# A change to a kernel

A Trainium2 kernel in raw Bass. Each change is traced through the code before it is run; then its result is given, and at the end why.

## The inputs

The reference program's inputs, by name, type and shape:

~~~text
x: float32 [4, 512, 512]
ctx_1024: float32 [4, 512, 256]
g_xattn: float32 [2]
g_ffn: float32 [2]
L0_xattn_in_proj_w: float32 [512, 256]
L0_xattn_conv_w: float32 [512, 4]
L0_xattn_conv_b: float32 [512]
L0_xattn_x_proj_w: float32 [48, 512]
L0_xattn_dt_proj_w: float32 [512, 16]
L0_xattn_dt_proj_b: float32 [512]
L0_xattn_A_log: float32 [512, 16]
L0_xattn_D: float32 [512]
L0_ffn_gate_weight: float32 [16, 512]
L0_ffn_expert_bias: float32 [16]
L0_ffn_gate_proj: float32 [16, 256, 512]
L0_ffn_up_proj: float32 [16, 256, 512]
L0_ffn_down_proj: float32 [16, 512, 256]
L0_ffn_shared_gate: float32 [256, 512]
L0_ffn_shared_up: float32 [256, 512]
L0_ffn_shared_down: float32 [512, 256]
L1_xattn_in_proj_w: float32 [512, 256]
L1_xattn_conv_w: float32 [512, 1, 4]
L1_xattn_conv_b: float32 [512]
L1_xattn_x_proj_w: float32 [48, 512]
L1_xattn_dt_proj_w: float32 [512, 16]
L1_xattn_dt_proj_b: float32 [512]
L1_xattn_A_log: float32 [512, 16]
L1_xattn_D: float32 [512]
L1_ffn_base_w: float32 [512, 512]
L1_ffn_base_b: float32 [512]
L1_ffn_router_w: float32 [8, 512]
L1_ffn_router_b: float32 [8]
L1_ffn_lora_A: float32 [8, 512, 16]
L1_ffn_lora_B: float32 [8, 16, 512]
~~~

## The kernel

This version passes the check below. Parts that the changes do not touch are left out, as marked.

~~~python
from contextlib import ExitStack
import concourse.bass as bass
from concourse import mybir
F32 = mybir.dt.float32
I32 = mybir.dt.int32
U32 = mybir.dt.uint32
ALU = mybir.AluOpType
ACT = mybir.ActivationFunctionType
AX = mybir.AxisListType
P = 128
NB, L, D = 4, 512, 512
DM, NS, DR, DC = 256, 16, 16, 4
ET, QT, KC = D // P, L // P, DM // P
NT = NB * QT
NE, TOPK, NGRP, GKEEP, SCALING = 16, 4, 4, 2, 2.5
GSZ = NE // NGRP
INNER = 256
# ... lines 18 to 24 stand in the diff
EPS = 1e-5
CHC = DC + 3 + NS
C_CB, C_DB, C_D, C_A = DC, DC + 1, DC + 2, DC + 3
STAGES = 2 * NB
HS = 2 * NS
BODY = 4
# ... lines 31 to 37 stand in the diff
    with ExitStack() as ctx:
        def sb(name, shape, dt=F32):
            return ctx.enter_context(nc.sbuf_tensor(name, shape, dt))
        def sem(name):
            return ctx.enter_context(nc.semaphore(name))
        X = sb("x_res", [P, NT, D])
        Y = sb("y_scan", [P, NB, ET, L])
        DEL = sb("delta", [P, 2, ET, L])
        DU = sb("du", [P, 2, ET, L])
        DA = sb("decay", [P, 2, 2, L])
        W = sb("state", [P, 4, 2, L])
        BC = sb("bc_rows", [P, 4, 2, L])
        SW = sb("softplus_tmp", [P, ET, L])
        ZS = sb("z_gate", [P, QT, D])
        YSB = sb("expert_out", [P, RT, D])
        HB = sb("hidden", [P, 2, 2 * TILE])
        MW = sb("expert_w", [P, 2, WPK])
        CTX = sb("ctx_t", [P, KC, L])
        INW = sb("in_w", [P, KC, D])
        XPW = sb("xproj_w", [P, 2, ET, DR + 2 * NS])
        DTW = sb("dt_w", [DR + 2 * NS, D])
        CH = sb("chan", [P, 2, ET, CHC])
        AN = sb("neg_a", [P, 2, ET, NS])
        XDBL = sb("x_dbl", [DR + 2 * NS, L])
        ID = sb("ident", [P, P])
        US = sb("upper", [P, P])
        ON = sb("ones", [P, P])
# ... lines 65 to 67 left out
        TG = sb("tanh_gates", [P, 4])
# ... lines 69 to 71 left out
        RS = sb("rstd", [P, QT])
        NBI = sb("neg_mean_rstd", [P, QT])
        SC = sb("scores", [P, QT, NE])
        RK = sb("rank", [P, NT, NE])
        CW = sb("route_w", [P, NT, NE])
        SEL = sb("selected", [P, NT, NE])
# ... lines 78 to 84 stand in the diff
        XN, XNT = Y[:, 2], Y[:, 3]
        XS = ZS[:, 0:RT]
        XST = flat(ZS[:, RT:QT]).rearrange("p (k r) -> p k r", k=ET)
        HT = HB[:, :, :].rearrange("p s (i r) -> p s i r", i=IT)
        T1, T2 = flat(ZS[:, 0:2]), flat(ZS[:, 2:4])
        GK = [W[:, 0:2].rearrange("p a b n -> p (a b) n"), W[:, 2:4].rearrange("p a b n -> p (a b) n"),
              DA[:, :, :, :].rearrange("p a b n -> p (a b) n"),
              MW[:, 1, 0:QT * D].rearrange("p (q n) -> p q n", q=QT)]
# ... lines 93 to 99 stand in the diff
        XN1, XNT1 = [DEL[:, 0], DEL[:, 1]], [DU[:, 0], DU[:, 1]]
        MID, MIDT = BC[:, 0, 0:1].rearrange("p a (q n) -> p (a q) n", q=QT), BC[:, 1, 0]
        PS = ctx.enter_context(nc.psum_tensor("banks", [P, 8, 512], F32))
        PRE = [PS[:, 4], PS[:, 5]]
        AUX = [PS[:, 6], PS[:, 7]]
# ... lines 105 to 111 stand in the diff
        xn_t = xn_d.rearrange("(b q p) n -> b p q n", p=P, q=QT)
# ... lines 113 to 116 left out
        ld_inw, ld_dtw, ld_ffn1 = sem("ld_inw"), sem("ld_dtw"), sem("ld_ffn1")
        ctx_in, bc_stored = sem("ctx_in"), sem("bc_stored")
        bc_in = [sem(f"bc_in{u}") for u in range(BODY)]
        xn_stored, zero_filled = sem("xn_stored"), sem("zero_filled")
        staged = [sem(f"staged{i}") for i in range(2)]
        scattered = [sem(f"scattered{i}") for i in range(2)]
        tw_in = [sem(f"tw_in{i}") for i in range(2)]
        xs_in, ys_stored, out_stored = sem("xs_in"), sem("ys_stored"), sem("out_stored")
        gathered = [sem(f"gathered{q}") for q in range(QT)]
        masks, zeroed, a_ready, tg_ready, counts = sem("masks"), sem("zeroed"), sem("a_ready"), sem("tg_ready"), sem("counts")
# ... lines 127 to 133 stand in the diff
        var_ready, std_step, std_ready, zn_ready, zs_ready = sem("var_ready"), sem("std_step"), sem("std_ready"), sem("zn_ready"), sem("zs_ready")
        yg_done, yt_done, xacc = sem("yg_done"), sem("yt_done"), sem("xacc")
        xn_ready, xnt_done, xnt_ready = sem("xn_ready"), sem("xnt_done"), sem("xnt_ready")
        router_done, sc_ready, ranked = sem("router_done"), sem("sc_ready"), sem("ranked")
        counted, counts_read, slots_ready = sem("counted"), sem("counts_read"), sem("slots_ready")
        shgu_done, shsil_ready, shh_ready, shdown_done, shacc = (
            sem("shgu_done"), sem("shsil_ready"), sem("shh_ready"), sem("shdown_done"), sem("shacc"))
        xt_done, xst_ready, gu_done, sil_ready, h_ready = (
            sem("xt_done"), sem("xst_ready"), sem("gu_done"), sem("sil_ready"), sem("h_ready"))
        hg_ready, y_done, yev, dve_step = sem("hg_ready"), sem("y_done"), sem("yev"), sem("dve_step")
# ... lines 144 to 149 stand in the diff
            return s % 2 if s < NB else s - NB
        def shared_banks(b, it):
            return PRE if b == NB - 1 and it == 0 else AUX
# ... lines 153 to 160 left out
        def _(sp):
# ... lines 162 to 175 left out
            def load_bc(s, i, u):
# ... lines 177 to 179 left out
                sp.dma_start(BC[:, u, :, :], src.rearrange("a c l -> (a c) l").partition_broadcast(P)
                             ).then_inc(bc_in[u], 16)
            def scan_loads(s, turn):
# ... lines 183 to 190 stand in the diff
                                  min_val=0, max_val=NE - 1)
                sp.dma_start(MW[:, slot, :], t["moe_w"][bass.ds(e, 1), :, :].rearrange("a p n -> p (a n)")
                             ).then_inc(tw_in[slot], 16)
            def load_tile_x(j):
                sp.wait_ge(xt_done, j)
                src = xs_t[bass.ds(j, 1)] if not isinstance(j, int) else xs_t[j:j + 1]
# ... lines 197 to 206 stand in the diff
            load_layer_dt(0)
            for layer in range(2):
                sp.dma_start(CH[:, layer], t[f"chan{layer}"].rearrange("(e p) n -> p e n", p=P)).then_inc(ld_chan, 16)
# ... lines 210 to 220 left out
            for s in range(FIRST_B):
# ... lines 222 to 228 left out
                if s < NB:
# ... lines 230 to 240 stand in the diff
            sp.wait_ge(xnt_done, QT * NB)
# ... lines 242 to 251 left out
            for i in range(2):
                sp.wait_ge(scattered[i], 16 * 2 * QT * TOPK)
            load_tile_x(0)
# ... lines 255 to 269 stand in the diff
                    load_bc(s, 0, u)
                with sp.Fori(0, TURNS - 1) as i:
                    tile_turn(s, i, False)
# ... lines 273 to 285 stand in the diff
            sp.wait_ge(out_stored, 16 * NB)
        @block.gpsimd
        def _(pool):
# ... lines 289 to 321 left out
            for s in range(FIRST_B):
# ... lines 323 to 326 left out
                for c in range(HPT):
# ... lines 328 to 330 left out
                    if c == 5:
# ... lines 332 to 338 stand in the diff
                    for k in range(TOPK):
# ... lines 340 to 342 left out
            for s in range(FIRST_B, STAGES):
# ... lines 344 to 346 left out
                for c in range(HPT):
                    mul_c(s, TURNS - 1, c)
                    if s + 1 < STAGES:
                        if c == 3:
                            step_round(s + 1)
                        if c == 4:
# ... lines 353 to 358 stand in the diff
                b, q = g // QT, g % QT
                if b:
                    pool.wait_ge(combined, TOPK * QT * (b - 1) + (TOPK - 1) * QT + q + 1)
                for k in range(TOPK):
# ... lines 363 to 368 stand in the diff
                sl = s % 2
                if s >= 2:
# ... lines 371 to 377 stand in the diff
                nc.scalar.activation(flat(DU[:, s % 2]), flat(DU[:, s % 2]), ACT.Silu).then_inc(u_ready, 1)
# ... lines 379 to 386 left out
            def step_abs(s, pair):
                if 2 <= s < NB + 2:
                    act.wait_ge(yt_done, QT * (s - 1))
                elif s == NB + 2:
                    act.wait_ge(scattered[0], 16 * 2 * QT * TOPK)
                elif s == NB + 3:
                    act.wait_ge(shgu_done, IT * NB)
# ... lines 394 to 401 stand in the diff
            def step_log(s):
                act.wait_ge(corr_ready, s + 1)
                nc.scalar.activation(flat(DEL[:, s % 2]), flat(DEL[:, s % 2]), ACT.Ln, bias=1.0).then_inc(ln_ready, 1)
# ... lines 405 to 411 left out
            def z_gate(f):
                act.wait_ge(zn_ready, 2 * f + 1)
                b = f % NB
                for q in range(QT):
                    ins = nc.scalar.activation(ZS[:, q, :], X[:, b * QT + q, :], ACT.Silu, bias=NBI[:, q:q + 1],
                                               scale=RS[:, q:q + 1])
                ins.then_inc(zs_ready, 1)
            def norm(f, xn):
                act.wait_ge(zn_ready, 2 * f + 2)
                if 0 < f < NB:
                    act.wait_ge(xn_stored, 16 * f)
                for q in range(QT):
                    nc.scalar.activation(xn[:, q, :], X[:, (f % NB) * QT + q, :], ACT.Identity, bias=NBI[:, q:q + 1],
                                         scale=RS[:, q:q + 1]).then_inc(xn_ready, 1)
# ... lines 426 to 442 left out
            def norm_t(f, xnt, ks):
                for k in ks:
                    act.wait_ge(xnt_done, ET * f + k + 1)
                    if 0 < f < NB:
                        act.wait_ge(shgu_done, IT * f)
                    nc.scalar.activation(xnt[:, k, :], AUX[k % 2], ACT.Copy).then_inc(xnt_ready, 1)
# ... lines 449 to 457 left out
            def tile_rows(j):
                act.wait_ge(xt_done, j + 1)
                if not isinstance(j, int) or j:
                    act.wait_ge(gu_done, j * 2)
                nc.scalar.activation(flat(XST), flat(XT), ACT.Copy).then_inc(xst_ready, 1)
            def tile_tanh(j, u, it):
                act.wait_ge(gu_done, j * 2 + it + 1)
                act.wait_ge(y_done, j * 2 + (PRE_Y - 2))
                nc.scalar.activation(HT[:, u % 2, it, :], PS[:, it, 0:TILE], ACT.Tanh, scale=0.5).then_inc(sil_ready, 1)
            def tile_out(j):
                act.wait_ge(ys_stored, j * 16 + PRE_YS)
                for r in range(RT):
                    act.wait_ge(y_done, j * 2 + (r + 1 + PRE_Y))
                    nc.scalar.activation(YSB[:, r, :], PS[:, 2 + r], ACT.Copy).then_inc(yev, 1)
# ... lines 472 to 493 left out
            for s in range(FIRST_B):
                f, p, g = s - 1, s + 1, s - 2
                act.wait_ge(delta_ready, s + 1)
                for c in range(HPT):
                    decay(s, 0, c)
                    if c == 1:
# ... lines 500 to 505 stand in the diff
                if s < NB:
                    with act.Fori(1, TURNS - 1) as i:
                        for c in range(HPT):
                            decay(s, i, c)
                turn = TURNS - 1 if s < NB else 1
# ... lines 511 to 528 stand in the diff
                        if s < NB:
# ... lines 530 to 532 left out
                            rstd_exp(2 * s)
# ... lines 534 to 541 stand in the diff
                for c in range(HPT):
                    decay(NB, i, c)
            act.wait_ge(w_free, HS * FIRST_B + PRE_W)
            nc.scalar.activation(flat(Y[:, 0]), flat(PS[:, 0:4]), ACT.Copy).then_inc(y4_ready, 1)
            tile_rows(0)
            def tile_turn(s, i, prep):
                for u in range(BODY):
# ... lines 549 to 560 stand in the diff
                        conv_silu(s + 1)
                    if prep == 2 and u < 2:
# ... lines 563 to 567 left out
                    if prep == 2 and u == 3:
                        seed(s + 1)
# ... lines 570 to 580 stand in the diff
                    rstd(2 * f)
# ... lines 582 to 596 left out
        def _(pe):
            def in_proj(s, pair):
                pe.wait_ge(ctx_in, 16 * (s + 1))
                pe.wait_ge(ld_inw, 16 * (lay(s) + 1))
# ... lines 601 to 610 stand in the diff
                pe.wait_ge(u_ready, s + 1)
                pe.wait_ge(ld_proj, 32)
                for et in range(ET):
                    mm = nc.tensor.matmul(PRE[0][0:DR + 2 * NS, :], XPW[:, lay(s), et, :], DU[:, s % 2, et, :],
                                          start=(et == 0), stop=(et == ET - 1))
                mm.then_inc(xproj_done, 1)
            def dt_proj(s, pair):
# ... lines 618 to 626 stand in the diff
                for et in range(ET):
                    nc.tensor.matmul(PS[:, et], ID[:, :], Y[:, yslot(s), et, :], start=True, stop=True)
            def sum_state(s, i, c):
                pe.wait_ge(mulc_done, i * HPT + (HS * s + c + 1 + PRE_MULC))
                for m in range(2):
                    mm = nc.tensor.matmul(PS[:, 2 * (c % 2) + m], ID[:, :], W[:, c % 4, m, :],
                                          start=False, stop=True, skip_group_check=True)
                mm.then_inc(w_free, 1)
            def y_transposes(f, y, lts):
                pe.wait_ge(yg_done, f + 1)
                for lt in lts:
                    if lt >= 2:
                        pe.wait_ge(xacc, QT * f + lt - 1)
                    for et in range(ET):
                        mm = nc.tensor.transpose(AUX[lt % 2][:, et * P:(et + 1) * P], y[:, et, lt * P:(lt + 1) * P], ID[:, :])
                    mm.then_inc(yt_done, 1)
            def norm_transposes(f, xn, ks):
                pe.wait_ge(xn_ready, QT * (f + 1))
                for k in ks:
                    if k >= 2:
                        pe.wait_ge(xnt_ready, ET * f + k - 1)
                    for q in range(QT):
                        mm = nc.tensor.transpose(AUX[k % 2][:, q * P:(q + 1) * P], xn[:, q, k * P:(k + 1) * P], ID[:, :])
                    mm.then_inc(xnt_done, 1)
# ... lines 651 to 657 left out
            def shared_in(b, it):
                pe.wait_ge(ld_shared, 16)
                if b == NB - 1 and it == 0:
                    pe.wait_ge(dt_read, ET * (NB + 2))
                elif b == NB - 1:
                    pe.wait_ge(counts_read, 1)
                elif it:
                    pe.wait_ge(shh_ready, IT * b + it)
                else:
                    pe.wait_ge(sc_ready, b + 1)
                for g in range(2):
                    for k in range(ET):
                        at = g * WGU + k * INNER + it * P
                        mm = nc.tensor.matmul(shared_banks(b, it)[g], MW[:, 0, at:at + P], XNT[:, k, :], start=(k == 0), stop=(k == ET - 1))
                mm.then_inc(shgu_done, 1)
# ... lines 673 to 680 left out
            def tile_transposes(j):
                pe.wait_ge(xs_in, j * 16 + 16)
                if not isinstance(j, int) or j:
                    pe.wait_ge(xst_ready, j)
                for k in range(ET):
                    for r in range(RT):
                        mm = nc.tensor.transpose(XT[:, k, r * P:(r + 1) * P], XS[:, r, k * P:(k + 1) * P], ID[:, :])
                mm.then_inc(xt_done, 1)
            def tile_in(j, u, half):
                pe.wait_ge(tw_in[u % 2], half * 16 + 16)
                pe.wait_ge(xst_ready, j + 1)
                for it in range(IT):
                    pe.wait_ge(h_ready, j * 2 + (it - 1 + PRE_H))
                    for g in range(2):
                        for k in range(ET):
                            at = g * WGU + k * INNER + it * P
                            mm = nc.tensor.matmul(PS[:, it, g * TILE:(g + 1) * TILE], MW[:, u % 2, at:at + P], XST[:, k, :],
# ... lines 698 to 711 stand in the diff
            for pair in range(2):
                in_proj(0, pair)
# ... lines 714 to 717 left out
            for s in range(FIRST_B):
                f, p, g = s - 1, s + 1, s - 2
# ... lines 720 to 734 stand in the diff
                        pe.wait_ge(xacc, QT * (f + 1))
# ... lines 736 to 741 left out
                turn = TURNS - 1 if s < NB else 1
# ... lines 743 to 760 stand in the diff
                        in_proj(p + 1, 0)
# ... lines 762 to 771 left out
            pe.wait_ge(shacc, QT * NB)
            tile_transposes(0)
            pe.wait_ge(y4_ready, 1)
# ... lines 775 to 782 stand in the diff
                    if prep == 1 and u == 3:
                        x_proj(s + 1)
                    if prep == 2 and u < 2:
# ... lines 786 to 813 stand in the diff
                        for k in range(ET):
# ... lines 815 to 826 stand in the diff
            def link(ins):
                steps[0] += 1
                ins.then_inc(dve_step, 1)
                dve.wait_ge(dve_step, steps[0])
            def conv(s, pair):
                sl = s % 2
                for m, j in enumerate(range(DC - 2, -1, -1)):
                    for h in range(2):
                        et, sh = 2 * pair + h, DC - 1 - j
                        if m == 0:
                            dve.wait_ge(tap_first, ET * s + et + 1)
# ... lines 838 to 844 stand in the diff
                dve.wait_ge(e_ready, 1)
                nc.vector.tensor_scalar(sw, dl, 1.0, -1.0, ALU.add, ALU.add).then_inc(w1_ready, 1)
# ... lines 847 to 870 left out
            def scan_add(f, lts, gate):
                for lt in lts:
                    dve.wait_ge(yt_done, QT * f + lt + 1)
                    xr = X[:, (f % NB) * QT + lt, :]
                    nc.vector.scalar_tensor_tensor(out=xr, in0=AUX[lt % 2], scalar=TG[:, gate:gate + 1], in1=xr, op0=ALU.mult,
                                                   op1=ALU.add).then_inc(xacc, 1)
# ... lines 877 to 890 left out
            def route(b):
# ... lines 892 to 929 left out
                nc.vector.tensor_tensor(cw, cw, tot.unsqueeze(2).to_broadcast([P, QT, NE]), ALU.mult).then_inc(ranked, 1)
            def slots():
                n2 = NT * NE
# ... lines 933 to 940 stand in the diff
                dve.wait_ge(counted, 1)
# ... lines 942 to 963 left out
                for k in range(TOPK):
                    link(nc.vector.tensor_scalar(is_k, RK[:, :, :], float(k), None, ALU.is_equal))
                    link(nc.vector.tensor_tensor(part, is_k, slot, ALU.mult))
                    link(nc.vector.reduce_sum(slk[:, k, :], part, AX.X))
# ... lines 968 to 977 stand in the diff
                u, h = c // 2, c % 2
                if h == 0:
                    dve.wait_ge(bc_in[u], i * 16 + 16 * (NS // BODY * s + 1))
                dve.wait_ge(w_free, i * (2 * BODY) + (HS * s + c + PRE_W - 3))
                nc.vector.tensor_tensor(W[:, c % 4], DU[:, s % 2, 2 * h:2 * h + 2, :], bcast2(BC[:, u, 0, :]),
                                        ALU.mult).then_inc(mulb_done, 1)
# ... lines 984 to 1001 left out
            def tile_hidden(j, u, it):
                h = HT[:, u % 2, it, :]
                dve.wait_ge(sil_ready, j * 2 + it + 1)
                nc.vector.scalar_tensor_tensor(out=h, in0=h, scalar=1.0, in1=PS[:, it, 0:TILE], op0=ALU.add,
                                               op1=ALU.mult).then_inc(hg_ready, 1)
                dve.wait_ge(hg_ready, j * 2 + it + 1)
                nc.vector.tensor_tensor(h, h, PS[:, it, TILE:2 * TILE], ALU.mult).then_inc(h_ready, 1)
# ... lines 1009 to 1014 left out
            def shared_add(b, qs):
                for q in qs:
                    dve.wait_ge(shdown_done, QT * b + q + 1)
                    xr = X[:, b * QT + q, :]
                    nc.vector.scalar_tensor_tensor(out=xr, in0=shared_out_bank(b, q), scalar=TG[:, 2:3], in1=xr, op0=ALU.mult,
                                                   op1=ALU.add).then_inc(shacc, 1)
# ... lines 1021 to 1032 left out
            for s in range(FIRST_B):
                f, p, g = s - 1, s + 1, s - 2
                dve.wait_ge(du_ready, s + 1)
                mul_b(s, 0, 0)
# ... lines 1037 to 1058 stand in the diff
                        conv(p, 1)
                if g >= 0:
                    shared_add(g, (2, 3))
                if s < NB:
                    with dve.Fori(1, TURNS - 1) as i:
                        mul_b(s, i, 0)
# ... lines 1065 to 1073 stand in the diff
                        dve.wait_ge(ld_x[s], 16)
# ... lines 1075 to 1096 left out
            def tile_turn(s, i, prep):
                mul_b(s, i, 0)
                for u in range(BODY):
# ... lines 1100 to 1106 stand in the diff
                        if h and c >= 2:
# ... lines 1108 to 1114 left out
            for s in range(FIRST_B, STAGES):
# ... lines 1116 to 1131 stand in the diff
                        nc.vector.scalar_tensor_tensor(out=xr, in0=GK[q][:, k, :], scalar=CWK[:, k, g:g + 1], in1=xr,
                                                       op0=ALU.mult, op1=ALU.add).then_inc(combined, 1)
# ... lines 1134 to 1143 left out
            def lora_gates(b):
# ... lines 1145 to 1159 left out
                nc.vector.tensor_tensor(
# ... lines 1161 to 1166 stand in the diff
                    nc.vector.scalar_tensor_tensor(out=xr, in0=PS[:, q], scalar=TG[:, 3:4], in1=xr, op0=ALU.mult,
                                                   op1=ALU.add).then_inc(x_final, 1)
            for b in range(NB + 1):
# ... lines 1170 to 1178 left out
                if l >= 0:
# ... lines 1180 to 1192 stand in the diff
    c = np.ascontiguousarray
    out = {"x": c(f["x"]), "ctxT": c(f["ctx_1024"].reshape(NB * L, DM).T),
# ... lines 1195 to 1205 left out
        rows = [w.transpose(0, 2, 1).reshape(n, ET, P, INNER).transpose(0, 2, 1, 3).reshape(n, P, WGU) for w in (gate, up)]
        rows.append(down.transpose(0, 2, 1).reshape(n, IT, P, D).transpose(0, 2, 1, 3).reshape(n, P, IT * D))
        return np.concatenate(rows, axis=2)
# ... lines 1209 to 1232 left out
~~~

## The check

Each version is built for the chip and then run in the instruction-level simulator with its race detector on. The run must end, and the outputs must be finite and agree with the reference within bounds. A version can fail by a data race, a semaphore race, a deadlock, NaN or inf, wrong values, a read of memory that it has not written, or a refusal by the build. The simulator fills memory that was never written with NaN and refuses most reads of bytes that still belong to an earlier tile.

## Change 1, to the kernel above

~~~diff
--- before.py
+++ after.py
@@ -18,7 +18,7 @@
 IT = INNER // P
 TILE = 256
 RT = TILE // P
-NTILE = NB * L * TOPK // TILE + NE
+NTILE = (NB * L * TOPK + NE * (TILE - 1)) // TILE
 WGU = ET * INNER
 WPK = 2 * WGU + IT * D
 E1, RANK1, LSCALE = 8, 16, 2.0
@@ -31,7 +31,9 @@
 TURNS = NS // BODY
 HPT = 2 * BODY
 FIRST_B = NB + 1
-TPS = NTILE // (STAGES - FIRST_B)
+TPS = -(-NTILE // (STAGES - FIRST_B))
+ZCH = TURNS * NB
+ZROWS = -(-NTILE * TILE // (P * ZCH))
 BIG = 3.0e38
 PRE_SCAN, PRE_MULC, PRE_W, PRE_H, PRE_Y, PRE_YEV, PRE_YS = 4, 8, 4, 2, 4, 2, 16
 def build(nc, t):
@@ -78,7 +80,7 @@
         SM = sb("small", [P, 8, QT * NE])
         SLU = sb("slots", [P, TOPK, NT], U32)
         CWK = sb("slot_w", [P, TOPK, NT])
-        TE = sb("tile_expert", [P, NTILE + 1], I32)
+        TE = sb("tile_expert", [P, NTILE], I32)
         def flat(ap):
             return ap.rearrange("p a b -> p (a b)")
         ST = SM[:, 7, 0:QT * 6].rearrange("p (q s) -> p q s", s=6)
@@ -93,7 +95,7 @@
         BW = MW[:, 0, 0:ET * D].rearrange("p (k n) -> p k n", k=ET)
         LA = MW[:, 0, ET * D:ET * D + ET * P].rearrange("p (k n) -> p k n", k=ET)
         LB = MW[:, 0, ET * D + ET * P:ET * D + ET * P + D]
-        BB = SW[0:1, 0, :]
+        BB = SW[:, 0, :]
         DAS = [DA[:, 0], DA[:, 1]] + [
             MW[:, 1, a * 2 * L:(a + 1) * 2 * L].rearrange("p (m n) -> p m n", m=2) for a in range(2)]
         STAGED = [XN, MW[:, 1, 0:QT * D].rearrange("p (q n) -> p q n", q=QT)]
@@ -105,7 +107,7 @@
         XT = flat(PS[:, 6:8]).rearrange("p (k r) -> p k r", k=ET)
         bc_d = nc.dram_tensor("bc_d", (STAGES, 2 * NS, L), F32, kind="Internal").ap()
         xn_d = nc.dram_tensor("xn_d", (NB * L, D), F32, kind="Internal").ap()
-        xs_d = nc.dram_tensor("xs_d", ((NTILE + 1) * TILE, D), F32, kind="Internal").ap()
+        xs_d = nc.dram_tensor("xs_d", (ZCH * ZROWS * P, D), F32, kind="Internal").ap()
         ys_d = nc.dram_tensor("ys_d", (NTILE * TILE, D), F32, kind="Internal").ap()
         xs_t = xs_d.rearrange("(j r p) n -> j p r n", p=P, r=RT)
         ys_t = ys_d.rearrange("(j r p) n -> j p r n", p=P, r=RT)
@@ -127,7 +129,7 @@
         inproj_done, tap_first, conv_step, u_ready = sem("inproj_done"), sem("tap_first"), sem("conv_step"), sem("u_ready")
         xproj_done, xdbl_ready, dt_done, dt_read = sem("xproj_done"), sem("xdbl_ready"), sem("dt_done"), sem("dt_read")
         e_ready, w1_ready, corr_ready, ln_ready = sem("e_ready"), sem("w1_ready"), sem("corr_ready"), sem("ln_ready")
-        relu_added = sem("relu_added")
+        relu_added, bias_ready, bias_added = sem("relu_added"), sem("bias_ready"), sem("bias_added")
         delta_ready, seed_ready, du_ready = sem("delta_ready"), sem("seed_ready"), sem("du_ready")
         da_ready, mulb_done, scan_done = sem("da_ready"), sem("mulb_done"), sem("scan_done")
         mulc_done, w_free, seeded, y4_ready = sem("mulc_done"), sem("w_free"), sem("seeded"), sem("y4_ready")
@@ -144,6 +146,8 @@
         combined, logit_done, exp_ready, shift_ready = sem("combined"), sem("logit_done"), sem("exp_ready"), sem("shift_ready")
         mid_done, midg_ready, midt_done, midt_ready, ffn_done, x_final = (
             sem("mid_done"), sem("midg_ready"), sem("midt_done"), sem("midt_ready"), sem("ffn_done"), sem("x_final"))
+        def pre_bank(s, et):
+            return PS[:, et] if s == 0 else PRE[et % 2]
         def lay(s):
             return s // NB
         def yslot(s):
@@ -183,8 +187,8 @@
                 for u in range(BODY):
                     load_bc(s, turn, u)
             def zero_fill(c):
-                sp.dma_start(xs_rows[:, bass.ds(c * per, per), :],
-                             YSB[:, 0:1, :].to_broadcast([P, per, D])).then_inc(zero_filled, 16)
+                sp.dma_start(xs_rows[:, bass.ds(c * ZROWS, ZROWS), :],
+                             YSB[:, 0:1, :].to_broadcast([P, ZROWS, D])).then_inc(zero_filled, 16)
             def load_tile_w(j, slot):
                 sp.wait_ge(y_done, j * 2 + (PRE_Y - 2))
                 e = sp.value_load(TE[0:1, bass.ds(j, 1)] if not isinstance(j, int) else TE[0:1, j:j + 1],
@@ -197,10 +201,8 @@
                 sp.dma_start(XS, src.rearrange("a p r n -> p (a r) n")).then_inc(xs_in, 16)
             def store_tile(j):
                 sp.wait_ge(yev, j * 2 + (2 + PRE_YEV))
-                dst = ys_t[bass.ds(j, 1)]
+                dst = ys_t[bass.ds(j, 1)] if not isinstance(j, int) else ys_t[j:j + 1]
                 sp.dma_start(dst.rearrange("a p r n -> p (a r) n"), YSB[:, :, :]).then_inc(ys_stored, 16)
-            rows = (NTILE + 1) * TILE // P
-            per = rows // 14
             xs_rows = xs_d.rearrange("(c p) n -> p c n", p=P)
             load_layer_in(0)
             load_ctx(0)
@@ -230,11 +232,11 @@
                     zero_fill(4 * s)
                 with sp.Fori(1, TURNS - 1) as i:
                     scan_loads(s, i)
-                    if s < NB - 1:
+                    if s < NB:
                         zero_fill(i + 4 * s)
                 if s < NB:
                     scan_loads(s, TURNS - 1)
-                    zero_fill(4 * s + (3 if s < NB - 1 else 1))
+                    zero_fill(4 * s + 3)
                 if s:
                     sp.wait_ge(xn_ready, QT * s)
                     sp.dma_start(xn_t[s - 1], XN).then_inc(xn_stored, 16)
@@ -255,15 +257,17 @@
             def tile_turn(s, i, last):
                 for u in range(BODY):
                     j = i * BODY + (TPS * (s - FIRST_B) + u)
-                    load_tile_x(j + 1)
-                    load_tile_w(j + 1, (u + 1) % 2)
+                    if not isinstance(j, int) or j < NTILE - 1:
+                        load_tile_x(j + 1)
+                        load_tile_w(j + 1, (u + 1) % 2)
                     if u:
                         store_tile(j - 1)
                     if u == 0:
                         load_bc(s, i, BODY - 1)
                     elif not last:
                         load_bc(s, i + 1, u - 1)
-                store_tile(i * BODY + (TPS * (s - FIRST_B) + BODY - 1))
+                if not isinstance(j, int) or j < NTILE:
+                    store_tile(j)
             for s in range(FIRST_B, STAGES):
                 sp.wait_ge(bc_stored, 16 * (s + 1))
                 for u in range(BODY - 1):
@@ -273,13 +277,14 @@
                 if s + 2 < STAGES:
                     load_ctx(s + 2)
                 tile_turn(s, TURNS - 1, True)
+            sp.wait_ge(y_done, 2 * NTILE + PRE_Y)
             for i in range(2):
-                sp.wait_ge(tw_in[i], 16 * (NTILE // 2 + 1 - i))
+                sp.wait_ge(tw_in[i], 16 * ((NTILE - i) // 2))
             sp.dma_start(BW, t["base_wT"].rearrange("(k p) n -> p k n", p=P)).then_inc(ld_ffn1, 16)
             sp.dma_start(LA, t["loraA"].rearrange("(k p) n -> p k n", p=P)).then_inc(ld_ffn1, 16)
             sp.dma_start(LB, t["loraB"]).then_inc(ld_ffn1, 16)
             sp.wait_ge(du_ready, STAGES)
-            sp.dma_start(BB, t["base_b"]).then_inc(ld_ffn1, 16)
+            sp.dma_start(BB, t["base_b"][0, :].partition_broadcast(P)).then_inc(ld_ffn1, 16)
             for b in range(NB):
                 sp.wait_ge(x_final, QT * (b + 1))
                 sp.dma_start(out_t[b], X[:, b * QT:(b + 1) * QT, :]).then_inc(out_stored, 16)
@@ -332,7 +337,7 @@
                         step_relu(s + 1)
                         step_sum(s + 1)
             pool.wait_ge(slots_ready, 2)
-            pool.wait_ge(zero_filled, 16 * 14)
+            pool.wait_ge(zero_filled, 16 * ZCH)
             for b in range(NB):
                 pool.wait_ge(staged[b % 2], 16 * (b // 2 + 1))
                 for q in range(QT):
@@ -353,6 +358,11 @@
                             step_relu(s + 1)
                         if c == 5:
                             step_sum(s + 1)
+            def add_bias(b):
+                pool.wait_ge(bias_ready, 1)
+                pool.wait_ge(xn_ready, QT * (NB + b + 1))
+                xr = X[:, b * QT:(b + 1) * QT, :]
+                nc.gpsimd.tensor_tensor(xr, xr, BB.unsqueeze(1).to_broadcast([P, QT, D]), ALU.add).then_inc(bias_added, 1)
             pool.wait_ge(w_free, HS * STAGES + PRE_W)
             pool.wait_ge(ys_stored, 16 * NTILE + PRE_YS)
             for g in range(NT):
@@ -363,6 +373,9 @@
                     nc.gpsimd.indirect_dma_start(
                         out=GK[q][:, k, :], out_offset=None, in_=ys_d,
                         in_offset=bass.IndirectOffsetOnAxis(ap=SLU[:, k, g:g + 1], axis=0)).then_inc(gathered[q], 16)
+                if q == QT - 1 and b:
+                    add_bias(b - 1)
+            add_bias(NB - 1)
         @block.scalar
         def _(act):
             def conv_tap(s, pair):
@@ -371,7 +384,7 @@
                     act.wait_ge(scan_done, HS * (s - 1) + PRE_SCAN)
                 for et in (2 * pair, 2 * pair + 1):
                     act.wait_ge(inproj_done, ET * s + et + 1)
-                    nc.scalar.activation(DU[:, sl, et, :], PRE[et % 2], ACT.Identity, bias=CH[:, lay(s), et, C_CB:C_CB + 1],
+                    nc.scalar.activation(DU[:, sl, et, :], pre_bank(s, et), ACT.Identity, bias=CH[:, lay(s), et, C_CB:C_CB + 1],
                                          scale=CH[:, lay(s), et, DC - 1:DC]).then_inc(tap_first, 1)
             def conv_silu(s):
                 act.wait_ge(conv_step, 3 * ET * (s + 1))
@@ -394,8 +407,8 @@
                 for et in (2 * pair, 2 * pair + 1):
                     act.wait_ge(dt_done, ET * s + et + 1)
                     bias = CH[:, lay(s), et, C_DB:C_DB + 1]
-                    nc.scalar.activation(DEL[:, s % 2, et, :], PRE[et % 2], ACT.Abs, bias=bias)
-                    nc.scalar.activation(Y[:, yslot(s), et, :], PRE[et % 2], ACT.Relu, bias=bias).then_inc(dt_read, 1)
+                    nc.scalar.activation(DEL[:, s % 2, et, :], pre_bank(s, et), ACT.Abs, bias=bias)
+                    nc.scalar.activation(Y[:, yslot(s), et, :], pre_bank(s, et), ACT.Relu, bias=bias).then_inc(dt_read, 1)
             def step_exp(s):
                 act.wait_ge(dt_read, ET * (s + 1))
                 nc.scalar.activation(flat(DEL[:, s % 2]), flat(DEL[:, s % 2]), ACT.Exp, scale=-1.0).then_inc(e_ready, 1)
@@ -500,6 +513,8 @@
                         conv_tap(p, 0)
                         if g >= 0:
                             shared_tanh(g, 1)
+                    if c == 3 and f >= 0:
+                        z_gate(f)
                     if c == 6:
                         conv_tap(p, 1)
                 conv_silu(p)
@@ -511,18 +526,19 @@
                 x_dbl(p)
                 if f >= 0:
                     rstd(2 * f + 1)
-                    norm(f, XN)
                 for c in range(HPT):
                     decay(s, turn, c)
+                    if c == 1 and f >= 0:
+                        norm(f, XN)
                     if c == 2:
                         step_abs(p, 0)
-                        if f >= 0:
-                            norm_t(f, XNT, (0, 1))
                     if c == 3:
                         step_abs(p, 1)
                         step_exp(p)
                         if f >= 0:
-                            norm_t(f, XNT, (2, 3))
+                            norm_t(f, XNT, (0, 1))
+                    if c == 4 and f >= 0:
+                        norm_t(f, XNT, (2, 3))
                     if c == 5:
                         if f >= 0:
                             route_exp(f)
@@ -534,8 +550,6 @@
                     if c == 6 and 0 <= f < NB - 1:
                         shared_tanh(f, 0)
                 seed(p)
-                if s < NB:
-                    z_gate(s)
             for it in range(IT):
                 shared_tanh(NB - 1, it)
             with act.Fori(2, TURNS) as i:
@@ -549,12 +563,18 @@
                     j = i * BODY + (TPS * (s - FIRST_B) + u)
                     if prep == 2 and u == 0:
                         x_dbl(s + 1)
+                    more = not isinstance(j, int) or j < NTILE - 1
+                    here = more or j < NTILE
                     decay(s, i, 2 * u)
-                    tile_tanh(j, u, 0)
+                    if here:
+                        tile_tanh(j, u, 0)
                     decay(s, i, 2 * u + 1)
-                    tile_tanh(j, u, 1)
-                    tile_rows(j + 1)
-                    tile_out(j)
+                    if here:
+                        tile_tanh(j, u, 1)
+                    if more:
+                        tile_rows(j + 1)
+                    if here:
+                        tile_out(j)
                     if prep == 1 and u < 2:
                         conv_tap(s + 1, u)
                     if prep == 1 and u == 3:
@@ -570,11 +590,13 @@
             for s in range(FIRST_B, STAGES):
                 act.wait_ge(delta_ready, s + 1)
                 prep = s + 1 < STAGES
-                with act.Fori(0, TURNS - 2 if prep else TURNS) as i:
+                with act.Fori(0, TURNS - 2 if prep else TURNS - 1) as i:
                     tile_turn(s, i, 0)
                 if prep:
                     tile_turn(s, TURNS - 2, 1)
-                    tile_turn(s, TURNS - 1, 2)
+                tile_turn(s, TURNS - 1, 2 if prep else 0)
+            act.wait_ge(ld_ffn1, 16 * 4)
+            nc.scalar.activation(BB, BB, ACT.Copy, scale=TG[:, 3:4]).then_inc(bias_ready, 1)
             for b in range(NB + 1):
                 f, l = NB + b, b - 1
                 if b < NB:
@@ -601,10 +623,10 @@
                 if s:
                     pe.wait_ge(dt_read, ET * s)
                 for et in (2 * pair, 2 * pair + 1):
-                    if pair:
+                    if pair and s:
                         pe.wait_ge(conv_step, 3 * ET * s + 4 + et - 1)
                     for k in range(KC):
-                        mm = nc.tensor.matmul(PRE[et % 2], INW[:, k, et * P:(et + 1) * P], CTX[:, k, :],
+                        mm = nc.tensor.matmul(pre_bank(s, et), INW[:, k, et * P:(et + 1) * P], CTX[:, k, :],
                                               start=(k == 0), stop=(k == KC - 1))
                     mm.then_inc(inproj_done, 1)
             def x_proj(s):
@@ -618,9 +640,9 @@
                 pe.wait_ge(xdbl_ready, s + 1)
                 pe.wait_ge(ld_dtw, 16 * (lay(s) + 1))
                 for et in (2 * pair, 2 * pair + 1):
-                    if pair:
+                    if pair and s:
                         pe.wait_ge(dt_read, ET * s + et - 1)
-                    nc.tensor.matmul(PRE[et % 2], DTW[2 * NS:, et * P:(et + 1) * P], XDBL[2 * NS:, :],
+                    nc.tensor.matmul(pre_bank(s, et), DTW[2 * NS:, et * P:(et + 1) * P], XDBL[2 * NS:, :],
                                      start=True, stop=True).then_inc(dt_done, 1)
             def sum_skip(s):
                 pe.wait_ge(seed_ready, s + 1)
@@ -698,14 +720,16 @@
                                                   start=(k == 0), stop=(k == ET - 1))
                     mm.then_inc(gu_done, 1)
             def tile_out(j, u):
-                pe.wait_ge(h_ready, j * 2 + (2 + PRE_H))
-                for r in range(RT):
-                    pe.wait_ge(yev, j * 2 + (r - 1 + PRE_YEV))
-                    for it in range(IT):
+                for it in range(IT):
+                    pe.wait_ge(h_ready, j * 2 + (it + 1 + PRE_H))
+                    for r in range(RT):
+                        if it == 0:
+                            pe.wait_ge(yev, j * 2 + (r - 1 + PRE_YEV))
                         at = 2 * WGU + it * D
                         mm = nc.tensor.matmul(PS[:, 2 + r], HT[:, u % 2, it, r * P:(r + 1) * P], MW[:, u % 2, at:at + D],
                                               start=(it == 0), stop=(it == IT - 1))
-                    mm.then_inc(y_done, 1)
+                        if it == IT - 1:
+                            mm.then_inc(y_done, 1)
             pe.sem_inc(w_free, PRE_W)
             pe.sem_inc(y_done, PRE_Y)
             pe.wait_ge(masks, 6)
@@ -720,15 +744,16 @@
                 if g >= 0:
                     shared_out(g, (0, 1))
                 if f >= 0:
-                    if g >= 0:
-                        pe.wait_ge(shacc, QT * g + 2)
-                    y_transposes(f, Y[:, yslot(f)], (0, 1))
+                    pe.wait_ge(yg_done, f + 1)
                 sum_skip(s)
                 for c in range(HPT):
                     sum_state(s, 0, c)
-                    if c == 1:
-                        if f >= 0:
-                            y_transposes(f, Y[:, yslot(f)], (2, 3))
+                    if c == 1 and f >= 0:
+                        if g >= 0:
+                            pe.wait_ge(shacc, QT * g + 2)
+                        y_transposes(f, Y[:, yslot(f)], (0, 1))
+                    if c == 2 and f >= 0:
+                        y_transposes(f, Y[:, yslot(f)], (2, 3))
                     if c == 3:
                         in_proj(p, 1)
                     if c == 5 and g >= 0:
@@ -743,18 +768,18 @@
                 dt_proj(p, 0)
                 for c in range(HPT):
                     sum_state(s, turn, c)
-                    if c == 0 and f >= 0:
-                        if g >= 0:
-                            pe.wait_ge(shacc, QT * (g + 1))
-                        norm_transposes(f, XN, (0, 1))
                     if c == 1:
                         dt_proj(p, 1)
                         if f >= 0:
-                            norm_transposes(f, XN, (2, 3))
+                            if g >= 0:
+                                pe.wait_ge(shacc, QT * (g + 1))
+                            norm_transposes(f, XN, (0, 1))
+                    if c == 2 and f >= 0:
+                        norm_transposes(f, XN, (2, 3))
                     if c == 3 and f >= 0:
                         route(f, XNT, GW, NE, router_done)
-                    if c == 4 and 0 <= f < NB - 1:
-                        shared_in(f, 0)
+                        if f < NB - 1:
+                            shared_in(f, 0)
                     if c == 5 and 0 <= f < NB - 1:
                         shared_in(f, 1)
                     if c == 6 and s < NB:
@@ -775,8 +800,11 @@
             def tile_turn(s, i, prep):
                 for u in range(BODY):
                     j = i * BODY + (TPS * (s - FIRST_B) + u)
+                    if isinstance(j, int) and j >= NTILE:
+                        break
                     tile_in(j, u, i * 2 + (TPS // 2 * (s - FIRST_B) + u // 2))
-                    tile_transposes(j + 1)
+                    if not isinstance(j, int) or j < NTILE - 1:
+                        tile_transposes(j + 1)
                     tile_out(j, u)
                     if prep == 1 and u < 2:
                         in_proj(s + 1, u)
@@ -786,28 +814,44 @@
                         dt_proj(s + 1, u)
             for s in range(FIRST_B, STAGES):
                 prep = s + 1 < STAGES
-                with pe.Fori(0, TURNS - 2 if prep else TURNS) as i:
+                with pe.Fori(0, TURNS - 2 if prep else TURNS - 1) as i:
                     tile_turn(s, i, 0)
                 if prep:
                     tile_turn(s, TURNS - 2, 1)
-                    tile_turn(s, TURNS - 1, 2)
+                tile_turn(s, TURNS - 1, 2 if prep else 0)
             pe.wait_ge(ld_ffn1, 16 * 4)
-            pe.wait_ge(xst_ready, NTILE + 1)
+            pe.wait_ge(xst_ready, NTILE)
             pe.wait_ge(yev, 2 * NTILE + PRE_YEV)
+            def base(b, q):
+                xnt = XNT1[b % 2]
+                for k in range(ET):
+                    nc.tensor.matmul(PS[:, q], xnt[:, k, q * P:(q + 1) * P], BW[:, k, :], start=(k == 0),
+                                     stop=(k == ET - 1))
             for b in range(NB + 1):
                 f, l = NB + b, b - 1
                 if l >= 0:
+                    if l:
+                        pe.wait_ge(x_final, QT * l)
+                    base(l, 0)
+                    base(l, 1)
                     pe.wait_ge(midg_ready, l + 1)
                     for q in range(QT):
                         mm = nc.tensor.transpose(PRE[1][:, q * P:(q + 1) * P], MID[:, q, :], ID[:, :])
                     mm.then_inc(midt_done, 1)
+                if b < NB:
+                    y_transposes(f, Y[:, b], (0, 1))
+                if l >= 0:
+                    base(l, 2)
+                if b < NB:
+                    y_transposes(f, Y[:, b], (2, 3))
+                if l >= 0:
+                    base(l, 3)
                     pe.wait_ge(midt_ready, l + 1)
                     for q in range(QT):
                         nc.tensor.matmul(PS[:, q], MIDT[:, q * P:(q + 1) * P], LB, start=False, stop=True,
                                          skip_group_check=True).then_inc(ffn_done, 1)
                 if b < NB:
                     xnt = XNT1[b % 2]
-                    y_transposes(f, Y[:, b], range(QT))
                     norm_transposes(f, XN1[b % 2], range(ET))
                     route(f, xnt, R1, E1, logit_done)
                     for q in range(QT):
@@ -815,12 +859,6 @@
                             mm = nc.tensor.matmul(PRE[0][:, q * P:(q + 1) * P], xnt[:, k, q * P:(q + 1) * P], LA[:, k, :],
                                                   start=(k == 0), stop=(k == ET - 1))
                     mm.then_inc(mid_done, 1)
-                    if b:
-                        pe.wait_ge(x_final, QT * b)
-                    for q in range(QT):
-                        for k in range(ET):
-                            nc.tensor.matmul(PS[:, q], xnt[:, k, q * P:(q + 1) * P], BW[:, k, :], start=(k == 0), stop=False)
-                        nc.tensor.matmul(PS[:, q], ON[0:1, :], BB, start=False, stop=True)
         @block.vector
         def _(dve):
             steps = [0]
@@ -838,7 +876,7 @@
                         else:
                             dve.wait_ge(conv_step, 3 * ET * s + 6 * pair + 2 * (m - 1) + h + 1)
                         nc.vector.scalar_tensor_tensor(
-                            out=DU[:, sl, et, sh:], in0=PRE[h][:, 0:L - sh], scalar=CH[:, lay(s), et, j:j + 1],
+                            out=DU[:, sl, et, sh:], in0=pre_bank(s, et)[:, 0:L - sh], scalar=CH[:, lay(s), et, j:j + 1],
                             in1=DU[:, sl, et, sh:], op0=ALU.mult, op1=ALU.add).then_inc(conv_step, 1)
             def step_first():
                 dl, sw, relu = flat(DEL[:, 0]), flat(SW[:, :, :]), flat(Y[:, yslot(0)])
@@ -933,8 +971,8 @@
                 by_e = lambda a: T1[:, a * n2:(a + 1) * n2].rearrange("p (e t) -> p e t", e=NE)
                 ct, ci, ex = by_e(0), by_e(1), by_e(2)
                 reset = T1[:, 3 * n2:4 * n2]
-                count, rows = SM[:, 6, 0:NTILE + 1], SM[:, 5, 0:8]
-                link(nc.vector.tensor_tensor_scan(count, ON[:, 0:NTILE + 1], ON[:, 0:NTILE + 1], 0.0, ALU.mult, ALU.add))
+                count, rows = SM[:, 6, 0:NTILE], SM[:, 5, 0:8]
+                link(nc.vector.tensor_tensor_scan(count, ON[:, 0:NTILE], ON[:, 0:NTILE], 0.0, ALU.mult, ALU.add))
                 link(nc.vector.tensor_scalar(rows, count[:, 0:8], -1.0, float(TILE), ALU.add, ALU.mult))
                 link(nc.vector.memset(reset, 1.0))
                 nc.vector.memset(reset.rearrange("p (e t) -> p e t", e=NE)[:, :, 0:1], 0.0)
@@ -968,10 +1006,10 @@
                     link(nc.vector.tensor_tensor(part, is_k, CW[:, :, :], ALU.mult))
                     link(nc.vector.reduce_sum(CWK[:, k, :], part, AX.X))
                 nc.vector.tensor_copy(SLU[:, :, :], slk).then_inc(slots_ready, 1)
-                ends = T1[:, 0:(NTILE + 1) * NE].rearrange("p (j e) -> p j e", e=NE)
-                link(nc.vector.tensor_tensor(ends, upto.unsqueeze(1).to_broadcast([P, NTILE + 1, NE]),
-                                             count.unsqueeze(2).to_broadcast([P, NTILE + 1, NE]), ALU.is_lt))
-                num = SM[:, 7, 0:NTILE + 1]
+                ends = T1[:, 0:(NTILE) * NE].rearrange("p (j e) -> p j e", e=NE)
+                link(nc.vector.tensor_tensor(ends, upto.unsqueeze(1).to_broadcast([P, NTILE, NE]),
+                                             count.unsqueeze(2).to_broadcast([P, NTILE, NE]), ALU.is_lt))
+                num = SM[:, 7, 0:NTILE]
                 link(nc.vector.reduce_sum(num, ends, AX.X))
                 nc.vector.tensor_scalar(TE[:, :], num, float(NE - 1), None, ALU.min).then_inc(slots_ready, 1)
             def mul_b(s, i, c):
@@ -1037,22 +1075,21 @@
                 for c in range(HPT):
                     if c == 3:
                         scan(s, 0, c)
-                        if 0 <= g:
-                            shared_add(g, (0, 1))
                         if f >= 0:
                             dve.wait_ge(w_free, HS * s + PRE_W)
                             scan_gate(f, Y[:, yslot(f)], flat(PS[:, 0:4]))
+                        if 0 <= g:
+                            shared_add(g, (0, 1))
                         conv(p, 0)
-                        if f >= 0:
-                            scan_add(f, (0, 1), 0)
                         mul_b(s, 0, c + 1)
                     else:
                         half(s, 0, c)
-                    if c == 1 and g >= 0:
+                    if c == 2 and g >= 0:
                         shared_hidden(g, 1)
                     if c == 4 and f >= 0:
+                        scan_add(f, (0, 1), 0)
+                    if c == 5 and f >= 0:
                         scan_add(f, (2, 3), 0)
-                    if c == 5 and f >= 0:
                         dve.wait_ge(xacc, QT * (f + 1))
                         stats(f)
                     if c == 6:
@@ -1065,9 +1102,9 @@
                         for c in range(HPT):
                             half(s, i, c)
                 turn = TURNS - 1 if s < NB else 1
-                mul_b(s, turn, 0)
                 if f >= 0:
                     norm_bias(2 * f + 1)
+                mul_b(s, turn, 0)
                 for c in range(HPT):
                     half(s, turn, c)
                     if c == 3 and s < NB:
@@ -1100,7 +1137,8 @@
                     j = i * BODY + (TPS * (s - FIRST_B) + u)
                     for h in range(2):
                         c = 2 * u + h
-                        tile_hidden(j, u, h)
+                        if not isinstance(j, int) or j < NTILE:
+                            tile_hidden(j, u, h)
                         if h and c >= 3:
                             add_y(s, i, c - 3)
                         half(s, i, c)
@@ -1116,16 +1154,17 @@
                 dve.wait_ge(du_ready, s + 1)
                 dve.wait_ge(w_free, HS * s + PRE_W)
                 prep = s + 1 < STAGES
-                with dve.Fori(0, TURNS - 2 if prep else TURNS) as i:
+                with dve.Fori(0, TURNS - 2 if prep else TURNS - 1) as i:
                     tile_turn(s, i, 0)
                 if prep:
                     tile_turn(s, TURNS - 2, 1)
-                    tile_turn(s, TURNS - 1, 2)
+                tile_turn(s, TURNS - 1, 2 if prep else 0)
             def combine(b):
-                for k in range(TOPK):
-                    for q in range(QT):
+                steps_kq = [(k, q) for q in range(QT) for k in range(TOPK)] if b == 0 else [
+                    (k, q) for k in range(TOPK) for q in range(QT)]
+                for n, (k, q) in enumerate(steps_kq):
                         if k:
-                            dve.wait_ge(combined, TOPK * QT * b + QT * (k - 1) + q + 1)
+                            dve.wait_ge(combined, TOPK * QT * b + n - (QT if b else 1) + 1)
                         else:
                             dve.wait_ge(gathered[q], 16 * TOPK * (b + 1))
                         xr, g = X[:, b * QT + q, :], b * QT + q
@@ -1161,6 +1200,7 @@
                     MID.rearrange("p q (e r) -> p (q e) r", r=RANK1), PRE[0].rearrange("p (n r) -> p n r", r=RANK1),
                     SM[:, 3, 0:QT * E1].unsqueeze(2).to_broadcast([P, QT * E1, RANK1]), ALU.mult).then_inc(midg_ready, 1)
             def lora_add(b):
+                dve.wait_ge(bias_added, b + 1)
                 for q in range(QT):
                     dve.wait_ge(ffn_done, QT * b + q + 1)
                     xr = X[:, b * QT + q, :]
@@ -1180,13 +1220,12 @@
                     lora_gates(l)
                 if b < NB:
                     scan_gate(f, Y[:, b], flat(Y[:, b]))
-                if l >= 0:
-                    lora_add(l)
-                if b < NB:
                     scan_add(f, range(QT), 1)
                     dve.wait_ge(xacc, QT * (f + 1))
                     stats(b)
                     norm_bias(2 * f + 1)
+                if l >= 0:
+                    lora_add(l)
 def _layouts(a):
     import numpy as np
     f = {k: np.asarray(v) for k, v in a.items()}
~~~

### Trace

1. Hunks in order.
- NTILE goes from 48 to 47; TPS becomes a ceiling; ZCH and ZROWS are new.
- TE shrinks to 47 columns. BB covers all partitions of `SW[:, 0, :]`. xs_d gets ZCH·ZROWS·P rows.
- `bias_ready`, `bias_added` and `pre_bank` are new; stage 0 uses banks 0 to 3.
- SP: zero fills, tile guards, tail waits, broadcast load of the bias.
- Pool: zero_filled target and `add_bias`.
- ACT: `z_gate`, `norm` and `norm_t` move; tile guards; BB is scaled.
- PE: `tile_out` puts `it` outside; transposes, `shared_in` and the final `base` move; the bias matmul goes.
- DVE: `scan_gate`, `scan_add`, `norm_bias`, `combine` and `lora_add` are reordered.

2. Tile count. (8192 + 16·255)//256 = 12272//256 = 47, which bounds the sum of per-expert ceilings. TPS = 16. ZROWS = ceil(12032/2048) = 6, so xs_d has 12288 rows, 96 groups of 128, and 48 whole tiles. The fills use c = 4s, 4s+1, 4s+2, 4s+3 for s = 0..3, so 0..15 each once, and `zero_filled` reaches 256 = 16·ZCH. Rows 0 to 12287 are all written.

3. Last tiles. For s = 7, loop trips 0..2 give j = 32..43, and the integer turn gives 44..47. SP loads up to j+1 = 46, stores 46 at u = 3, and skips 47. ACT and PE stop `tile_rows` and `tile_transposes` at 46. At j = 47 PE breaks, with no preparation due at prep 0; ACT still issues its decays and DVE its halves. Totals are xst_ready 47, yev 94+2, ys_stored 16·47+16 and y_done 94+4. Each matches its tail wait.

4. Is `tw_in[i] >= 16 * ((NTILE - i) // 2)` too weak? Slot 0 loads tiles 0,2,..,46, 24 loads, while the wait asks 23·16. Tile 46 has half = 6+16+1 = 23, so PE waited for 384 before using it, and SP has already waited for `y_done` 98. The last load and its readers are therefore ordered before BW overwrites slot 0. The low number does no harm.

5. `tile_out`. Banks 2 and 3 hold separate groups, so interleaving clears no bits of the other; the Trainium skill's PSUM page says `first_mm` clears only its own bank. With it = 0, h_ready is needed to 2j+3; with it = 1, to 2j+4. The yev wait precedes each bank's start. `y_done` rises on the stopping matmuls. The order holds.

6. Stage 0 banks. `in_proj(0)` fills PS 0..3, conv reads them, and `dt_proj(0)` follows u_ready, x_proj and xdbl_ready, which need all 12 conv steps. ACT reads the dt results, waits dt_read 4 in `step_exp`, and later seeds; `sum_skip(0)` waits `seed_ready`. Stage 1 uses PRE after dt_read 4, and its pair 1 keeps the conv_step waits. No bank is overwritten early.

7. First turn of stage s: could the moves form a cycle? `scan_gate(f)` needs `z_gate(f)`, now at ACT c = 3, which needs an earlier norm_bias(2f). DVE reaches c = 3 with mul_b(3), needing w_free 32s+4, already present. PE waits yg_done f+1 before `sum_skip`, so banks 0..3 are read first. PE does sum_state 0 and 1, then transposes 0,1 after shacc 4g+2, supplied at DVE c = 3. DVE half 4 needs w_free 32s+6, supplied by sum_state 1; then scan_add(0,1) frees PE's transposes 2,3. Half 5 needs sum_state 2, which comes before those transposes. scan_add(2,3) then gives PE its xacc wait at c = 5. `shared_hidden(g, 1)` at c = 2 still precedes `shared_add`. No cycle remains.

8. Is X or RS/NBI altered before the later `z_gate`? scan_add(f) follows yt_done, yg_done and zs_ready, so X is safe. stats(f) and rstd(2f+1) come after the gate. ZS for block f is written after scan_gate(f-1), one stage before.

9. Last turn. norm(f) is at ACT c = 1; PE at c = 1 runs dt_proj(p,1), freed by step_abs(p,0) at ACT c = 2, then transposes 0,1. At c = 2 PE waits xnt_ready 4f+1, given by norm_t at ACT c = 3, after step_abs(p,1) whose dt_done is already posted. norm_t(2,3) at c = 4 feeds the route at PE c = 3. `shared_in(f, 0)` waits sc_ready; route_exp is at ACT c = 5. With sum_state 0..3 done, DVE may issue mul_b up to 7, so the scans behind decay 5 are available. The setter of sc_ready is in left-out lines. The DVE norm_bias before mul_b waits only on ACT's rstd, which needs neither that mul_b nor its sums.

10. combine(0) runs q outside. Its waits are `combined >= n`, the preceding step. Pool's reuse of GK[q] for b = 1 waits 13+q, while reads of GK[q] end at 4(q+1): 4≤13, 8≤14, 12≤15, 16≤16. For b > 0 the target reduces to 16b+4(k-1)+q+1, as before. This closes.

11. Bias. `base_b` row 0 is loaded across P partitions after du_ready 8, so SW is free. ACT waits ld_ffn1 64, scales by TG[:, 3:4] and posts bias_ready. Is TG ordered for ACT? DVE's scan_adds use TG, and ACT has since waited on DVE's zn_ready. Copy with a per-partition scale fits the Trainium skill's ScalarE page, where scale may be a [128,1] pointer and the table does not change it. Pool has two SBUF inputs and an SBUF output, legal.

12. `add_bias(b)` waits xn_ready 4(5+b), exactly norm of f = 4+b, after ACT's gate reads of X. `lora_add(b)` waits bias_added b+1 and precedes x_final and the store. Gated base plus gated bias equals the old sum. Cycle? Pool issues all gathers of b before add_bias(b-1), needing bias_ready and norm of the previous block. DVE reaches combine(b) without bias_added b+1. Closed.

13. Final PE. base(l,·) waits x_final 4l, so banks are read out; l = 0 is covered by yev. The start matmul sets the bits, and LB adds with start=False. XNT1[l%2] is rewritten only after norm transposes issued later on PE; the Trainium skill says matmuls complete in order. DVE now does scan_add before lora_add, and PE's transposes come before ffn_done; MIDT copies depend on midt_done. ACT's order there is left out, but the old PE waited midt_ready before y_transposes, so the copy already came before norm.

14. Weighing: no certain fault found. The riskiest new access is Pool's in-place write of X, closed by `pool.wait_ge(xn_ready, QT * (NB + b + 1))` and `dve.wait_ge(bias_added, b + 1)`. Remaining doubt lies in the left-out ACT and route lines. The forecast is a pass.

Verdict before the run: it passes the check (chance of passing: 77 in 100).

### Result

The version passed the check.

## Why change 1 passed

A near version produced NaN or inf:

~~~text
NonfiniteError: xs_d has 128000 nan elements, 97.65625%
~~~

From that version to this one:

~~~diff
--- before.py
+++ after.py
@@ -33,4 +33,6 @@
 FIRST_B = NB + 1
 TPS = -(-NTILE // (STAGES - FIRST_B))
+ZCH = TURNS * NB
+ZROWS = -(-NTILE * TILE // (P * ZCH))
 BIG = 3.0e38
 PRE_SCAN, PRE_MULC, PRE_W, PRE_H, PRE_Y, PRE_YEV, PRE_YS = 4, 8, 4, 2, 4, 2, 16
@@ -106,5 +108,5 @@
         bc_d = nc.dram_tensor("bc_d", (STAGES, 2 * NS, L), F32, kind="Internal").ap()
         xn_d = nc.dram_tensor("xn_d", (NB * L, D), F32, kind="Internal").ap()
-        xs_d = nc.dram_tensor("xs_d", ((NTILE) * TILE, D), F32, kind="Internal").ap()
+        xs_d = nc.dram_tensor("xs_d", (ZCH * ZROWS * P, D), F32, kind="Internal").ap()
         ys_d = nc.dram_tensor("ys_d", (NTILE * TILE, D), F32, kind="Internal").ap()
         xs_t = xs_d.rearrange("(j r p) n -> j p r n", p=P, r=RT)
@@ -186,6 +188,6 @@
                     load_bc(s, turn, u)
             def zero_fill(c):
-                sp.dma_start(xs_rows[:, bass.ds(c * per, per), :],
-                             YSB[:, 0:1, :].to_broadcast([P, per, D])).then_inc(zero_filled, 16)
+                sp.dma_start(xs_rows[:, bass.ds(c * ZROWS, ZROWS), :],
+                             YSB[:, 0:1, :].to_broadcast([P, ZROWS, D])).then_inc(zero_filled, 16)
             def load_tile_w(j, slot):
                 sp.wait_ge(y_done, j * 2 + (PRE_Y - 2))
@@ -202,6 +204,4 @@
                 dst = ys_t[bass.ds(j, 1)] if not isinstance(j, int) else ys_t[j:j + 1]
                 sp.dma_start(dst.rearrange("a p r n -> p (a r) n"), YSB[:, :, :]).then_inc(ys_stored, 16)
-            rows = (NTILE) * TILE // P
-            per = rows // (4 * NB)
             xs_rows = xs_d.rearrange("(c p) n -> p c n", p=P)
             load_layer_in(0)
@@ -338,5 +338,5 @@
                         step_sum(s + 1)
             pool.wait_ge(slots_ready, 2)
-            pool.wait_ge(zero_filled, 16 * 4 * NB)
+            pool.wait_ge(zero_filled, 16 * ZCH)
             for b in range(NB):
                 pool.wait_ge(staged[b % 2], 16 * (b // 2 + 1))
~~~

The easiest break is the zero fill of xs_d. The scatter writes only routed rows, but `load_tile_x` reads whole 256-row tiles, so the padding must be filled first. With NTILE = 47 there are 47·256/128 = 94 groups of 128 rows to cover in 16 fills. The rounding up in `ZROWS = -(-NTILE * TILE // (P * ZCH))` gives 6, and 16·6 = 96 groups cover all 94. xs_d is sized `ZCH * ZROWS * P` = 12288 rows, so the last fill stays inside it.

The near version used `per = rows // (4 * NB)` = 94//16 = 5. Its 16 fills covered 80 groups, rows 0 to 10239. Tiles 40 to 46, 14 groups or 1792 rows, got no zeros. The message's 128000 elements at 97.65625% imply 131072 in all, one tile of 256·512. Thus 250 rows were NaN and 6 were finite, likely scattered tokens.

The wait was not at fault: `16 * 4 * NB` and `16 * ZCH` are both 256. It counts fills, not rows. The starting kernel had 98 groups and 14 fills of 7, an exact division. The deciding rule, that unwritten memory holds NaN, comes from the stated check; the row counts come from the code.

The trace in hindsight. The forecast was right. Step 2 decided it: ZROWS = 6, fills 0 to 15 each once, rows 0 to 12287 written. It showed coverage without comparing it with a rounded-down division, which is where the near version failed. Step 14 instead called Pool's in-place write of X the riskiest access; that was a ranking, and the runs do not test it. Steps 9, 13 and 14 left doubt on unprinted lines: the setter of sc_ready and ACT's order in the final loop. The pass settles these for the simulator's check; a chip run is not run.

To carry over. When a change alters a tile count that a fixed number of fill DMAs must cover, multiply fills by rows per fill and compare with every row later read, since a floor division leaves a tail that the semaphore count does not reveal. If the size is rounded up, check the buffer is sized to match.
